# A change to a kernel

A Trainium2 kernel in raw Bass. Each change is traced through the code before it is run; then its result is given, and at the end why.

## The inputs

From the reference program:

~~~python
kernel_name = 'mk_adaln_ffn_d1_seqx_r4_737d5c'
~~~

The reference program's inputs, by name, type and shape:

~~~text
x: float32 [8, 256, 512]
cond_2048: float32 [8, 512]
L0_cond_W_emb: float32 [512, 1024]
L0_cond_b_emb: float32 [1024]
L0_cond_g_norm: float32 [512]
L0_cond_W_qkv: float32 [512, 1536]
L0_cond_g_q: float32 [32]
L0_cond_g_k: float32 [32]
L0_cond_W_out: float32 [512, 512]
L0_ffn_down_w: float32 [512, 256]
L0_ffn_down_b: float32 [256]
L0_ffn_up_w: float32 [256, 512]
L0_ffn_up_b: float32 [512]
L0_ffn_router_w: float32 [512, 8]
L0_ffn_router_b: float32 [8]
L0_ffn_shared_w1: float32 [256, 256]
L0_ffn_shared_b1: float32 [256]
L0_ffn_shared_w2: float32 [256, 256]
L0_ffn_shared_b2: float32 [256]
L0_ffn_core_w: float32 [512, 512]
L0_ffn_core_b: float32 [512]
L0_ffn_e0_w1: float32 [256, 256]
L0_ffn_e0_b1: float32 [256]
L0_ffn_e0_w2: float32 [256, 256]
L0_ffn_e0_b2: float32 [256]
L0_ffn_e1_w1: float32 [256, 512]
L0_ffn_e1_b1: float32 [512]
L0_ffn_e1_w2: float32 [512, 256]
L0_ffn_e1_b2: float32 [256]
L0_ffn_e2_w1: float32 [256, 768]
L0_ffn_e2_b1: float32 [768]
L0_ffn_e2_w2: float32 [768, 256]
L0_ffn_e2_b2: float32 [256]
L0_ffn_e3_w1: float32 [256, 1024]
L0_ffn_e3_b1: float32 [1024]
L0_ffn_e3_w2: float32 [1024, 256]
L0_ffn_e3_b2: float32 [256]
L0_ffn_e4_w1: float32 [256, 256]
L0_ffn_e4_b1: float32 [256]
L0_ffn_e4_w2: float32 [256, 256]
L0_ffn_e4_b2: float32 [256]
L0_ffn_e5_w1: float32 [256, 512]
L0_ffn_e5_b1: float32 [512]
L0_ffn_e5_w2: float32 [512, 256]
L0_ffn_e5_b2: float32 [256]
L0_ffn_e6_w1: float32 [256, 768]
L0_ffn_e6_b1: float32 [768]
L0_ffn_e6_w2: float32 [768, 256]
L0_ffn_e6_b2: float32 [256]
L0_ffn_e7_w1: float32 [256, 1024]
L0_ffn_e7_b1: float32 [1024]
L0_ffn_e7_w2: float32 [1024, 256]
L0_ffn_e7_b2: float32 [256]
~~~

## The kernel

This version passes the check below. Parts that the changes do not touch are left out, as marked.

~~~python
from contextlib import ExitStack
import concourse.bass as bass
from concourse import mybir
ALU = mybir.AluOpType
ACT = mybir.ActivationFunctionType
AX = mybir.AxisListType
F32 = mybir.dt.float32
F32R = mybir.dt.float32r
BF16 = mybir.dt.bfloat16
I32 = mybir.dt.int32
U32 = mybir.dt.uint32
P = 128
# ... lines 13 to 17 left out
class Sem:
    def __init__(self, sem):
        self.sem, self.count = sem, 0
    def inc(self, ins, by=1):
        ins.then_inc(self.sem, by)
        self.count += by
        return self.count
def adaln_moe_program(nc, a, out):
    x, cond = a["x"], a["cond"]
    NB, SEQ, D = x.shape
    L = a["down_w"].shape[1]
    E = len(HID)
    NT = NB * SEQ // P
    TB = SEQ // P
# ... lines 32 to 42 left out
    ST = 2 * P
    REGION = NB * SEQ + ST
    MAXT = 2 * NB * SEQ // ST + E
# ... lines 46 to 50 left out
    assert SEQ == 256 and D == 512 and L == 256 and DH == 32 and TB == 2
    xt_dram = x.rearrange("b (t p) d -> p (b t) d", p=P)
    out_dram = out.rearrange("b (t p) d -> p (b t) d", p=P)
    slots_dram = nc.dram_tensor("slots_scratch", [E * REGION, L], F32).ap()
    y_dram = nc.dram_tensor("y_scratch", [(MAXT + 1) * ST, L], F32).ap()
    ght_dram = nc.dram_tensor("ght_scratch", [P, NB, LC * SEQ], F32).ap()
    with ExitStack() as top:
        def sbt(name, shape, dt=F32, ctx=top):
            return ctx.enter_context(nc.sbuf_tensor(name, shape, dt))
        def sem(name):
            return top.enter_context(nc.semaphore(name))
        bank = {n: top.enter_context(nc.psum_tensor("ps_" + n, [P, 512], F32))
                for n in ("mm", "t0", "t1", "s0", "s1", "a0", "a1", "pv")}
        b_t, b_s, b_a = (bank["t0"], bank["t1"]), (bank["s0"], bank["s1"]), (bank["a0"], bank["a1"])
        b_mm, b_pv = bank["mm"], bank["pv"]
        resid = sbt("resid", [P, NT, D])
        ident = sbt("ident", [P, P])
        logits = sbt("logits", [P, NT, E])
        onehot = sbt("onehot", [P, 2, NT, E])
        slotf = sbt("slotf", [P, 2, NT])
        counts = sbt("counts", [P, E])
# ... lines 72 to 77 stand in the diff
            def pair(name, shape):
                return sb(name + "_hi", shape, F32R), sb(name + "_lo", shape, F32R)
# ... lines 80 to 82 left out
            w_down = pair("w_down", [P, KC, L])
# ... lines 84 to 89 left out
            k_tok = sb("k_tok", [P, TB, HEADS, QW], F32R)
            stacks = sb("stacks", [P, 8, 512], F32R)
# ... lines 92 to 107 stand in the diff
            sel = sb("sel", [P, HG, P], F32R)
            rden = sb("rden", [P, TB, HG])
# ... lines 110 to 112 left out
            ssx = sb("ssx", [P, NT])
            rx = sb("rx", [P, NT])
# ... lines 115 to 122 left out
            down_bias = sb("down_bias", [P, L])
# ... lines 124 to 136 left out
            def twice(n):
                return qkraw[:, n, :].rearrange("p (h d) -> p h d", d=DH).unsqueeze(2).to_broadcast([P, HEADS, 2, DH])
            d_x = [sem(f"d_x{b}") for b in range(NB)]
            d_small, d_wemb = sem("d_small"), [sem("d_wemb0"), sem("d_wemb1")]
            d_w = [sem("d_w0"), sem("d_w1")]
# ... lines 142 to 148 stand in the diff
            v_xs, e_xT, a_xaff, v_xT = sem("v_xs"), sem("e_xT"), sem("a_xaff"), sem("v_xT")
            e_qkv, a_mm = sem("e_qkv"), sem("a_mm")
# ... lines 151 to 154 left out
            e_ST, a_exp, e_PV, v_rden, v_norm = sem("e_ST"), sem("a_exp"), sem("e_PV"), sem("v_rden"), sem("v_norm")
            e_oT, a_of, v_oT = sem("e_oT"), sem("a_of"), sem("v_oT")
# ... lines 157 to 164 stand in the diff
            for c in range(KC):
# ... lines 166 to 178 left out
            def _(sp):
# ... lines 180 to 194 left out
                def load_part(n):
                    src, _, size = parts[n]
                    if n >= 2:
                        sp.wait_ge(v_wsplit.sem, n - 1 if n <= KC else n)
# ... lines 199 to 221 left out
                sp.dma_start(y_dram.rearrange("(n p) d -> p n d", p=P),
                             gh_tok[:, 0, :].unsqueeze(1).to_broadcast([P, (MAXT + 1) * ST // P, L])).then_inc(d_yzero, 16)
# ... lines 224 to 227 left out
                sp.wait_ge(d_yzero, 16)
            @block.gpsimd
            def _(pool):
                pc.inc(pool.memset(ident[:], 0.0))
                pool.wait_ge(p_const, 1)
                pc.inc(pool.affine_select(out=ident[:], in_=ident[:], compare_op=ALU.not_equal, fill=1.0,
                                          base=0, pattern=[[-1, P]], channel_multiplier=1))
                pc.inc(pool.memset(negmax_row[:].bitcast(F32), 0.0))
                pc.inc(pool.memset(gh_tok[:], 0.0))
                pc.inc(pool.memset(ones[:], 1.0))
                pool.wait_ge(p_const, 5)
                pc.inc(pool.affine_select(out=before[:], in_=ones[:], compare_op=ALU.is_gt, fill=0.0,
                                          base=0, pattern=[[1, P]], channel_multiplier=-1))
                pc.inc(pool.iota(iota_e[:], pattern=[[1, E + 1]], base=0, channel_multiplier=0,
                                 allow_small_or_imprecise_dtypes=True))
                pc.inc(pool.memset(chosen_sum[:, 0, :], 0.0))
# ... lines 244 to 258 stand in the diff
                        pool.wait_ge(a_mm, 6 * b + n + 1)
# ... lines 260 to 263 left out
                        pool.tensor_tensor(sq[:, n % 2, :], qkraw[:, n, :], qkraw[:, n, :], ALU.mult).then_inc(p_sq, 1)
                        if n % 2 == 0:
                            if n == 0 and b == 0:
                                pool.wait_ge(v_ada, 2)
                            pool.wait_ge(p_sq, 4 * b + n + 1)
# ... lines 269 to 278 stand in the diff
                    act.wait_ge(d_x[b], 16)
# ... lines 280 to 285 left out
                def split_hi(n):
                    act.wait_ge(d_w[n % 2], 16 * (n // 2 + 1))
                    _, (hi, _), size = parts[n]
                    a_wsplit.inc(act.activation(hi, stage_of(n)[:, 0:size], ACT.Copy))
# ... lines 290 to 298 left out
                def copy_chunk(b, n):
                    act.wait_ge(e_qkv, 6 * b + n + 1)
                    if n < 4:
                        act.activation(qkraw[:, n, :], b_mm[:], ACT.Copy).then_inc(a_mm, 1)
                    else:
                        act.activation(v_tok[:, n - 4, :, 0:DH], b_mm[:].rearrange("p (h d) -> p h d", d=DH),
                                       ACT.Copy).then_inc(a_mm, 1)
                def q_hi(b):
                    for n in range(4):
                        act.wait_ge(v_qn, 4 * b + n + 1)
                        act.activation(quarter(n, 0), twice(n), ACT.Copy).then_inc(a_qhi, 1)
# ... lines 310 to 312 left out
                def exp(b, h):
                    act.wait_ge(e_ST, HEADS * b + h + 1)
                    act.activation(att[:, h % 4, :], b_a[h % 2][:], ACT.Exp).then_inc(a_exp, 1)
# ... lines 316 to 321 left out
                act.wait_ge(v_wsplit.sem, W_QKV_PARTS)
                copy_chunk(0, 0)
                split_hi(W_QKV_PARTS)
                copy_chunk(0, 1)
                row_squares(2)
                row_squares(3)
# ... lines 328 to 339 stand in the diff
                x_affine(1)
                act.wait_ge(v_wsplit.sem, NPART)
                for b in range(NB):
                    for g in range(NG + 1):
# ... lines 344 to 349 left out
                        if g < NG and b + 1 < NB:
                            copy_chunk(b + 1, g)
# ... lines 352 to 354 left out
                    if b + 1 < NB:
                        copy_chunk(b + 1, 4)
                        q_hi(b + 1)
# ... lines 358 to 362 left out
                    if b + 1 < NB:
                        copy_chunk(b + 1, 5)
# ... lines 365 to 369 left out
                    for t in range(TB):
                        act.wait_ge(v_h, 2 * b + t + 1)
                        act.activation(gh_tok[:, t, :], gh_tok[:, t, :], ACT.Gelu).then_inc(a_gh, 1)
# ... lines 373 to 377 left out
            def _(dve):
                def step(ins):
                    dve.wait_ge(v_step.sem, v_step.inc(ins))
# ... lines 381 to 388 left out
                def split_lo(n):
                    dve.wait_ge(a_wsplit.sem, n + 1)
                    _, (hi, lo), size = parts[n]
                    v_wsplit.inc(dve.tensor_tensor(lo, stage_of(n)[:, 0:size], hi.bitcast(F32), ALU.subtract))
                def scale_x(b):
                    for t in range(TB):
                        i = b * TB + t
                        dve.tensor_scalar(xs[:, t * D:(t + 1) * D], resid[:, i, :], rx[:, i:i + 1], None,
                                          ALU.mult).then_inc(v_xs, 1)
                def split_x(b):
# ... lines 399 to 402 left out
                    dve.tensor_tensor(lo, xs[:], hi.bitcast(F32), ALU.subtract).then_inc(v_xT, 1)
                def sum_squares(b, n):
                    dve.wait_ge(p_sq, 4 * b + n + 1)
                    dve.tensor_reduce(ss[:, n, :], sq[:, n % 2, :].rearrange("p (h d) -> p h d", d=DH),
                                      AX.X, ALU.add).then_inc(v_ss, 1)
                def normalise_qk(b):
# ... lines 409 to 412 left out
                    for n in range(4):
                        q = qkraw[:, n, :].rearrange("p (h d) -> p h d", d=DH)
                        dve.tensor_tensor(q, q, rs[:, n, :].unsqueeze(2).to_broadcast([P, HEADS, DH]),
                                          ALU.mult).then_inc(v_qn, 1)
                    for n in range(4):
                        dve.wait_ge(a_qhi, 4 * b + n + 1)
                        dve.tensor_tensor(quarter(n, 1), twice(n), quarter(n, 0).bitcast(F32), ALU.subtract).then_inc(v_qlo, 1)
                def choose(b):
                    tiles = slice(b * TB, (b + 1) * TB)
                    dve.wait_ge(v_logits, b + 1)
                    for t in range(TB):
                        ins = dve.max(top8[:, t, :], logits[:, b * TB + t, :])
                        v_step.inc(ins)
                    dve.wait_ge(v_step.sem, v_step.count)
                    for t in range(TB):
                        v_step.inc(dve.max_index(idx8[:, t, :], top8[:, t, :], logits[:, b * TB + t, :]))
                    dve.wait_ge(v_step.sem, v_step.count)
                    step(dve.tensor_copy(idxf[:], idx8[:]))
                    if b >= 1:
                        step(dve.tensor_copy(chosen_sum[:, 0, :], chosen_sum[:, TB, :]))
                    for k in range(2):
                        v_step.inc(dve.tensor_tensor(onehot[:, k, tiles, :], iota_e[:, 0:E].unsqueeze(1).to_broadcast([P, TB, E]),
                                                     idxf[:, :, k:k + 1].to_broadcast([P, TB, E]), ALU.is_equal))
                    dve.wait_ge(v_step.sem, v_step.count)
                    step(dve.tensor_tensor(chosen[:], onehot[:, 0, tiles, :], onehot[:, 1, tiles, :], ALU.add))
                    for t in range(TB):
                        ins = dve.tensor_tensor(chosen_sum[:, t + 1, :], chosen_sum[:, t, :], chosen[:, t, :], ALU.add)
# ... lines 440 to 455 stand in the diff
                    dve.reciprocal(rden[:], pv[:, :, :, DH]).then_inc(v_rden, 1)
                    dve.wait_ge(v_rden, NG * b + g + 1)
                    for t in range(TB):
                        o = o_tok[:, t, g * HG * DH:(g + 1) * HG * DH].rearrange("p (j d) -> p j d", d=DH)
                        dve.tensor_tensor(o, pv[:, t, :, 0:DH], rden[:, t, :].unsqueeze(2).to_broadcast([P, HG, DH]),
                                          ALU.mult).then_inc(v_norm, 1)
                def row_max(b, h):
                    dve.wait_ge(e_S, HEADS * b + h + 1)
                    dve.tensor_reduce(rowmax[:, (h // HG) % 2, :, h % HG], b_s[h % 2][:].rearrange("p (t k) -> p t k", t=TB),
                                      AX.X, ALU.max).then_inc(v_max, 1)
                dve.wait_ge(e_condT, 1)
                dve.tensor_copy(condT[:], b_s[0][:, 0:KC * NB].rearrange("p (c b) -> p c b", b=NB)).then_inc(v_condT, 1)
# ... lines 468 to 474 left out
                step(dve.tensor_copy(rs_b[:], b_s[1][:, 0:64]))
                for c in range(1, KC):
                    step(dve.tensor_tensor(rs_b[:], rs_b[:], b_s[1][:, c * 64:(c + 1) * 64], ALU.add))
                ada = rs_b[:].rearrange("p (f b) -> p f b", b=NB)
                step(dve.tensor_tensor(aff_shift[:], ada[:, KC:, :], bemb_col[:, KC:].unsqueeze(2).to_broadcast([P, KC, NB]), ALU.add))
                step(dve.tensor_tensor(aff_scale[:], ada[:, 0:KC, :], bemb_col[:, 0:KC].unsqueeze(2).to_broadcast([P, KC, NB]), ALU.add))
                gn = gnorm_col[:].unsqueeze(2).to_broadcast([P, KC, NB])
                dve.scalar_tensor_tensor(out=aff_scale[:], in0=aff_scale[:], scalar=1.0, in1=gn,
                                         op0=ALU.add, op1=ALU.mult).then_inc(v_ada, 1)
                dve.scalar_tensor_tensor(out=gqk[:], in0=gqk[:], scalar=float(DH) ** -0.5, in1=gk_b[:],
                                         op0=ALU.mult, op1=ALU.mult).then_inc(v_ada, 1)
# ... lines 486 to 506 left out
                dve.wait_ge(a_ssx, NT)
                rsqrt(rx[:, 2 * TB:NT], rs_b[:, 0:NT - 2 * TB], ssx[:, 2 * TB:NT], D)
                for b in range(NB):
                    for g in range(NG + 1):
# ... lines 511 to 518 left out
                        if g < NG:
                            row_max(b, HG * g + HG - 1)
                            dve.wait_ge(e_mT, NG * b + g + 1)
# ... lines 522 to 528 stand in the diff
                            sum_squares(b + 1, g)
                    for i in range(2):
# ... lines 531 to 533 left out
                        dve.tensor_tensor(oT[1][:, i, :], o_f[:, i, :], oT[0][:, i, :].bitcast(F32), ALU.subtract).then_inc(v_oT, 1)
# ... lines 535 to 538 left out
                    for i in range(2):
                        dve.wait_ge(e_yT, 2 * b + i + 1)
                        dve.tensor_tensor(y_f[:, i, :], b_s[i][:], o_f[:, i, :], ALU.add).then_inc(v_y, 1)
                    for i in range(2):
                        dve.wait_ge(a_yhi, 2 * b + i + 1)
                        dve.tensor_tensor(yT[1][:, i, :], y_f[:, i, :], yT[0][:, i, :].bitcast(F32), ALU.subtract).then_inc(v_ylo, 1)
                    for i in range(2):
                        dve.wait_ge(a_gyhi, 2 * b + i + 1)
                        dve.tensor_tensor(gyT[1][:, i, :], gy_f[:, i, :], gyT[0][:, i, :].bitcast(F32), ALU.subtract).then_inc(v_gylo, 1)
                    for t in range(TB):
                        dve.wait_ge(e_down, TB * (b + 1))
                        if b >= 1:
                            dve.wait_ge(d_slots, 64 * b)
                        else:
                            dve.wait_ge(d_yzero, 16)
                        dve.tensor_tensor(gh_tok[:, t, :], b_a[0][:, t * L:(t + 1) * L], down_bias[:], ALU.add).then_inc(v_h, 1)
                    dve.wait_ge(e_router, b + 1)
                    dve.tensor_tensor(logits[:, b * TB:(b + 1) * TB, :], b_pv[:, 0:TB * E].rearrange("p (t e) -> p t e", e=E),
                                      router_bias[:].unsqueeze(1).to_broadcast([P, TB, E]), ALU.add).then_inc(v_logits, 1)
                    if b + 2 < NB:
                        split_x(b + 2)
                    for t in range(TB):
# ... lines 561 to 569 stand in the diff
                    pe.matmul(out_ap, lhs[0], rhs[0], start=first, stop=False)
                    pe.matmul(out_ap, lhs[0], rhs[1], start=False, stop=False)
# ... lines 572 to 585 left out
                def qkv(b, n, c):
# ... lines 587 to 592 left out
                    if b == 0 and n == 0:
                        pe.wait_ge(v_wsplit.sem, c + 1)
# ... lines 595 to 618 left out
                def scores(b, h):
# ... lines 620 to 625 left out
                    elif b >= 1:
                        pe.wait_ge(v_core, TB * b)
                    st = stacks[:, h % 8, :]
                    for t in range(TB):
                        mm = pe.matmul(b_s[h % 2][:, t * SEQ:(t + 1) * SEQ], st[:, t * P:(t + 1) * P], st[:, SEQ:2 * SEQ],
# ... lines 631 to 638 left out
                def scores_T(b, h):
# ... lines 640 to 649 left out
                    for k in range(TB):
                        o = b_a[h % 2][:, k * SEQ:(k + 1) * SEQ]
# ... lines 652 to 664 stand in the diff
                    if j == 0:
                        if g >= 1:
                            pe.wait_ge(v_norm, 2 * (NG * b + g))
                        else:
                            pe.wait_ge(a_mm, 6 * b + 6)
                            if b >= 1:
                                pe.wait_ge(v_slot, b)
                    for t in range(TB):
                        for k in range(TB):
                            o = (t * HG + j) * VW
                            mm = pe.matmul(b_pv[:, o:o + VW], att[:, h % 4, k * SEQ + t * P:k * SEQ + (t + 1) * P],
# ... lines 676 to 690 left out
                def y_T(b):
                    pe.wait_ge(v_oT, 4 * (b + 1))
                    if b == 0:
                        pe.wait_ge(v_wsplit.sem, W_OUT_PARTS)
# ... lines 695 to 701 left out
                def down_and_router(b):
                    pe.wait_ge(a_yhi, 2 * (b + 1))
                    pe.wait_ge(v_ylo, 2 * (b + 1))
                    if b == 0:
                        pe.wait_ge(v_wsplit.sem, W_DOWN_PARTS)
# ... lines 707 to 733 left out
                for c in range(KC):
                    mm = pe.transpose(b_s[0][:, c * NB:(c + 1) * NB], cond_row[:, c * P:(c + 1) * P], ident[0:NB, 0:NB])
                mm.then_inc(e_condT, 1)
                pe.wait_ge(v_condT, 1)
                for c in range(KC):
                    pe.wait_ge(d_wemb[c % 2], 16 * (c // 2 + 1))
                    for f in range(2 * KC):
                        mm = pe.matmul(b_s[1][:, c * 64 + f * NB:c * 64 + (f + 1) * NB], emb_stage[c % 2][:, f * P:(f + 1) * P],
# ... lines 742 to 748 left out
                for b in range(NB):
                    for g in range(NG + 1):
                        for j in range(HG):
# ... lines 752 to 759 left out
                                scores(b, h - 1)
# ... lines 761 to 767 stand in the diff
                            values(b, HG * g - 1)
# ... lines 769 to 779 left out
                        x_T(b + 2)
# ... lines 781 to 789 stand in the diff
            def pair(name, shape):
# ... lines 791 to 794 left out
            acc = sb("acc", [P, NT, L])
# ... lines 796 to 798 left out
            ghT_f = sb("ghT_f", [P, 2, QB * LC * SEQ])
# ... lines 800 to 806 stand in the diff
            sb1_col = sb("sb1_col", [P, HB])
            bias_out = sb("bias_out", [P, 2, D])
            w_up = pair("w_up", [P, LC * D])
            count_i = sb("count_i", [P, E], I32)
            tiles_f = sb("tiles_f", [P, E])
            first_f = sb("first_f", [P, E + 1])
            row_f = sb("row_f", [P, 3, E])
            route_i = sb("route_i", [P, 3, E + 1], I32)
            y_rows = sb("y_rows", [P, 2, NT])
            y_idx = sb("y_idx", [P, 2, NT], U32)
            picked = sb("picked2", [P, 2, NT, E])
            ex = sb("ex", [P, NT, E])
            gate = sb("gate", [P, 2, NT])
            zz = sb("zz", [P, 4, NT])
            gx = sb("gx", [P, NT, KX])
            corr_rhs = sb("corr_rhs", [KX, L])
            accT = pair("accT", [P, 2, LC * P])
            YR = 4
            y_got = ghT_f[:].rearrange("p q (r k l) -> p (q r) k l", r=YR // 2, k=2)
            gxT = wst[0][0:KX].rearrange("p k w n -> p (k w n)")[:, 0:NT * P]
            upst = wst[0][:, NBK[0]].rearrange("p w n -> p (w n)")
            assert LC * D == 2 * LC * BLK and NT * P <= NBK[2] * 2 * LC * BLK
# ... lines 829 to 832 left out
            pk, vk = Sem(sem("pk")), Sem(sem("vk"))
            v_tiles, v_rows, v_idx = sem("v_tiles"), sem("v_rows"), sem("v_idx")
            v_gate, a_gate, v_gates = sem("v_gate"), sem("a_gate"), sem("v_gates")
            a_whi, v_whi, p_wlo = sem("a_whi"), sem("v_whi"), sem("p_wlo")
            v_ghi, v_glo = sem("v_ghi"), sem("v_glo")
            e_h, a_gelu, v_hhi, v_hlo = sem("e_h"), sem("a_gelu"), sem("v_hhi"), sem("v_hlo")
# ... lines 839 to 849 stand in the diff
            def step_of(nb, k, hb):
# ... lines 851 to 857 left out
            def first_tiles(eng):
                eng.wait_ge(v_tiles, 1)
                return [0] + [eng.value_load(route_i[0:1, 0, e:e + 1], min_val=e, max_val=MAXT) for e in range(1, E + 1)]
            def rows(dram, first):
                return dram[bass.ds(first, ST), :].rearrange("(t p) d -> p t d", p=P)
# ... lines 863 to 870 left out
            def _(sp):
# ... lines 872 to 889 left out
                sp.dma_start(corr_rhs[2 * E:KX, :], a["s_b2"].unsqueeze(0)).then_inc(d_misc, 16)
                sp.dma_start(upst.rearrange("p (c n) -> p c n", c=LC),
                             a["up_w"].rearrange("(c p) n -> p c n", p=P)).then_inc(d_misc, 16)
# ... lines 893 to 898 stand in the diff
                    r = sp.value_load(route_i[0:1, 1, e:e + 1], min_val=e * REGION, max_val=(e + 1) * REGION - ST)
                    sp.dma_start(rows(slots_dram, r), y_slots[:]).then_inc(d_pad, 16)
                sp.wait_ge(d_pad, 16 * E)
                for e in range(E):
                    with sp.Fori(first[e], first[e + 1]) as T:
                        sp.wait_ge(e_x, T + 1)
                        sp.dma_start(x_slots[:], rows(slots_dram, nc.s_assert_within(
                            (T - first[e]) * ST + e * REGION, e * REGION, (e + 1) * REGION - ST,
                            skip_runtime_bounds_check_because="T is a tile of expert e, which has at most REGION // ST"))).then_inc(d_xs, 16)
                        sp.wait_ge(a_y, T * 2 + Y0)
                        sp.dma_start(rows(y_dram, T * ST), y_slots[:]).then_inc(d_y, 16)
                sp.wait_ge(e_x, first[E] + 1)
                sp.dma_start(x_slots[:], rows(slots_dram, 0)).then_inc(d_xs, 16)
                sp.wait_ge(a_y, first[E] * 2 + Y0)
                sp.dma_start(rows(y_dram, first[E] * ST), y_slots[:]).then_inc(d_y_last, 16)
                sp.wait_ge(d_y_last, 16)
                for e in range(E):
                    r = sp.value_load(route_i[0:1, 2, e:e + 1], min_val=ST, max_val=(MAXT + 1) * ST - 1)
                    sp.dma_start(corr_rhs[e:e + 1, :], y_dram[bass.ds(r, 1), :]).then_inc(d_m, 16)
                for i in range(NT):
                    sp.wait_ge(v_up, i + 1)
                    sp.dma_start(out_dram[:, i, :], resid[:, i, :]).then_inc(d_out, 16)
                sp.wait_ge(d_out, 16 * NT)
            @block.gpsimd
            def _(pool):
                pk.inc(pool.memset(y_slots[:], 0.0))
                pk.inc(pool.memset(gx[:, :, E:2 * E], 1.0))
                pk.inc(pool.memset(gx[:, :, 2 * E:KX], SHARED_SCALE))
                def split_lo(n, src, slot):
                    for w, hi_ready in ((0, a_whi), (1, v_whi)):
                        pool.wait_ge(hi_ready, n + 1)
                        pool.tensor_tensor(ring[1][:, slot, w, :], src[:, w, :], ring[0][:, slot, w, :].bitcast(F32),
                                           ALU.subtract).then_inc(p_wlo, 1)
# ... lines 932 to 937 stand in the diff
                pool.wait_ge(v_ulo, 1)
# ... lines 939 to 941 left out
                for e in range(2, E):
# ... lines 943 to 946 left out
                    if e == 4:
                        pool.wait_ge(d_misc, 16 * MISC)
                        pk.inc(pool.tensor_tensor(bias_out[:, 0, :], bias_out[:, 0, :], bias_out[:, 1, :], ALU.add))
                    if e >= 4:
                        pool.wait_ge(pk.sem, P_CONST + 1)
                        for i in range((e - 4) * NT // 4, (e - 3) * NT // 4):
                            pk.inc(pool.tensor_tensor(resid[:, i, :], resid[:, i, :], bias_out[:, 0, :], ALU.add))
                pool.wait_ge(v_idx, 1)
                pool.wait_ge(d_y_last, 16)
                for i in range(NT):
                    if i >= YR:
                        pool.wait_ge(v_sum, i - YR + 1)
                    for k in range(2):
                        pool.indirect_dma_start(
                            out=y_got[:, i % YR, k, :], out_offset=None, in_=y_dram,
                            in_offset=bass.IndirectOffsetOnAxis(ap=y_idx[:, k, i:i + 1], axis=0),
                            bounds_check=(MAXT + 1) * ST - 1, oob_is_err=True).then_inc(d_got[i % YR], 16)
            @block.scalar
            def _(act):
# ... lines 966 to 971 left out
                def gelu(bank_, k, hb, bias):
# ... lines 973 to 980 stand in the diff
                        for hb in range(HB):
# ... lines 982 to 987 left out
                    if u >= 1:
                        for tt in range(2):
# ... lines 990 to 997 stand in the diff
                for e in range(E):
# ... lines 999 to 1003 left out
                    with act.Fori(first[e], first[e + 1]) as T:
# ... lines 1005 to 1011 left out
                        act.wait_ge(d_y, T * 16 + 16)
# ... lines 1013 to 1018 stand in the diff
                        act.wait_ge(e_up, i - 1)
                    act.activation(accT[0][:, i % 2, :], bank[("t0", "t1")[i % 2]][:, 0:LC * P], ACT.Copy).then_inc(a_ahi, 1)
            @block.vector
            def _(dve):
                def step(ins):
                    dve.wait_ge(vk.sem, vk.inc(ins))
                def split_gh(q):
# ... lines 1026 to 1030 left out
                    dve.tensor_tensor(ghT[1][:, q % 2, :], ghT_f[:, q % 2, :], ghT[0][:, q % 2, :].bitcast(F32),
                                      ALU.subtract).then_inc(v_glo, 1)
# ... lines 1033 to 1036 left out
                def split_hid(k, hb, done, by):
                    dve.wait_ge(a_gelu, done)
                    dve.tensor_copy(hid[0][:, k % 2, hb, :], hid_f[:, k % 2, hb, :]).then_inc(v_hhi, by)
# ... lines 1040 to 1063 stand in the diff
                        step(dve.tensor_tensor(picked[:, k], onehot[:, k], row_f[:, 2, :].unsqueeze(1).to_broadcast([P, NT, E]), ALU.mult))
                    step(dve.tensor_reduce(y_rows[:], picked[:], AX.X, ALU.add))
                    step(dve.tensor_tensor(y_rows[:], y_rows[:], slotf[:], ALU.add))
                    dve.tensor_copy(y_idx[:], y_rows[:]).then_inc(v_idx, 1)
                def probabilities():
                    dve.wait_ge(a_gate, 1)
                    step(dve.tensor_reduce(zz[:, 0, :], ex[:], AX.X, ALU.add))
                    step(dve.reciprocal(zz[:, 1, :], zz[:, 0, :]))
                    dve.wait_ge(v_idx, 1)
                    step(dve.tensor_tensor(picked[:, 1], onehot[:, 1], ex[:], ALU.mult))
                    step(dve.tensor_reduce(zz[:, 2, :], picked[:, 1], AX.X, ALU.add))
                    step(dve.tensor_tensor(zz[:, 2, :], zz[:, 2, :], zz[:, 1, :], ALU.mult))
                    dve.tensor_tensor(zz[:, 2, :], zz[:, 2, :], zz[:, 1, :], ALU.subtract).then_inc(v_gate, 1)
                def gates():
                    dve.wait_ge(a_gate, 2)
                    step(dve.tensor_scalar(zz[:, 3, :], zz[:, 2, :], 1.0, None, ALU.add))
                    step(dve.reciprocal(gate[:, 0, :], zz[:, 3, :]))
                    step(dve.tensor_tensor(gate[:, 1, :], gate[:, 0, :], zz[:, 2, :], ALU.mult))
                    for k in range(2):
                        step(dve.tensor_tensor(picked[:, k], onehot[:, k], gate[:, k, :].unsqueeze(2).to_broadcast([P, NT, E]), ALU.mult))
                    step(dve.tensor_tensor(picked[:, 0], picked[:, 0], picked[:, 1], ALU.add))
                    dve.wait_ge(pk.sem, P_CONST)
                    dve.tensor_scalar(gx[:, :, 0:E], picked[:, 0], -1.0, 1.0, ALU.mult, ALU.add).then_inc(v_gates, 1)
                for u in range(NB):
# ... lines 1088 to 1094 stand in the diff
                        route()
# ... lines 1096 to 1103 stand in the diff
                for e in range(E):
                    if e + 1 < E:
# ... lines 1106 to 1109 left out
                    with dve.Fori(first[e], first[e + 1]) as T:
                        for k in range(nb):
                            for hb in range(HB):
# ... lines 1113 to 1118 stand in the diff
                    dve.wait_ge(e_gxT, q + 1)
                    dve.tensor_copy(gxT[:, q * 4 * P:(q + 1) * 4 * P], h_bank[q // 2][q % 2][0:KX, :]).then_inc(v_gxT, 1)
                for i in range(NT + 2):
                    if i < NT:
                        dve.wait_ge(d_got[i % YR], 32 * (i // YR + 1))
                        for k in range(2):
                            step(dve.scalar_tensor_tensor(out=acc[:, i, :], in0=y_got[:, i % YR, k, :], scalar=gate[:, k, i:i + 1],
                                                          in1=acc[:, i, :], op0=ALU.mult, op1=ALU.add))
                        dve.wait_ge(e_corr, i + 1)
                        dve.tensor_tensor(acc[:, i, :], acc[:, i, :], h_bank[0][i % 2][:, 0:L], ALU.add).then_inc(v_sum, 1)
                    if 1 <= i <= NT:
                        w = i - 1
                        dve.wait_ge(a_ahi, w + 1)
                        dve.tensor_tensor(accT[1][:, w % 2, :], bank[("t0", "t1")[w % 2]][:, 0:LC * P], accT[0][:, w % 2, :].bitcast(F32),
                                          ALU.subtract).then_inc(v_alo, 1)
                    if i >= 2:
                        w = i - 2
                        dve.wait_ge(e_up, w + 1)
                        if w == 0:
                            dve.wait_ge(pk.sem, P_RESID + NT)
                        dve.tensor_tensor(resid[:, w, :], resid[:, w, :], y_bank[0][w % 2][:], ALU.add).then_inc(v_up, 1)
            @block.tensor
            def _(pe):
                def terms(lhs, rhs):
                    return ((lhs[0], rhs[0]), (lhs[0], rhs[1]), (lhs[1], rhs[0]))
                def hidden(out_bank, slot, hb, x_by_feature):
# ... lines 1145 to 1148 left out
                    for i, (l, r) in enumerate(k_terms):
                        mm = pe.matmul(out_bank[:, 0:ST], l, r, start=i == 0, stop=i == len(k_terms) - 1)
                    return mm
                def output(banks, slot, parity, hb, first_of_tile, last_of_tile):
                    for tt in range(2):
                        lhs = [w[:, parity, hb, tt * P:(tt + 1) * P] for w in hid]
                        for i, (l, r) in enumerate(terms(lhs, [w[:, slot, 1, hb * L:(hb + 1) * L] for w in ring])):
                            mm = pe.matmul(banks[tt][:, 0:L], l, r, start=first_of_tile and i == 0, stop=last_of_tile and i == 2)
# ... lines 1157 to 1169 left out
                def x_T(ready):
                    pe.wait_ge(d_xs, ready)
                    for c in range(LC):
# ... lines 1173 to 1184 stand in the diff
                first = first_tiles(pe)
                pe.wait_ge(a_y, Y0)
                x_T(16)
                for e in range(E):
# ... lines 1189 to 1191 left out
                    def expert_hidden(T, k):
                        for hb in range(HB):
                            hidden(h_bank[k % 2][hb], slots[k], hb,
                                   lambda c: [w[:, c * ST:(c + 1) * ST] for w in xT]).then_inc(e_h, step_of(nb, k, hb))
                    with pe.Fori(first[e], first[e + 1]) as T:
                        pe.wait_ge(v_xlo, T + 1)
                        expert_hidden(T, 0)
                        for k in range(nb):
# ... lines 1200 to 1205 left out
                            for hb in range(HB):
                                pe.wait_ge(v_hlo, event(T, k, hb))
                                output(y_bank[0], slots[k], k % 2, hb, (k, hb) == (0, 0), (k, hb) == (nb - 1, HB - 1))
# ... lines 1209 to 1213 left out
                def corr(i):
                    if i >= 2:
                        pe.wait_ge(v_sum, i - 1)
                    pe.matmul(h_bank[0][i % 2][:, 0:L], gxT[:, i * P:(i + 1) * P], corr_rhs[:], start=True, stop=True).then_inc(e_corr, 1)
                pe.wait_ge(v_gxT, NT // 4)
# ... lines 1219 to 1250 left out
    E = len(HID)
# ... lines 1252 to 1270 left out
~~~

## The check

Each version is built for the chip and then run in the instruction-level simulator with its race detector on. The run must end, and the outputs must be finite and agree with the reference within bounds. A version can fail by a data race, a semaphore race, a deadlock, NaN or inf, wrong values, a read of memory that it has not written, or a refusal by the build. The simulator fills memory that was never written with NaN and refuses most reads of bytes that still belong to an earlier tile.

## Change 1, to the kernel above

~~~diff
--- before.py
+++ after.py
@@ -72,6 +72,43 @@
         region0 = sbt("region0", [P, E])
         iota_e = sbt("iota_e", [P, E + 1])
         slot_idx = sbt("slot_idx", [P, 2, NT], U32)
+        gh_tok = sbt("gh_tok", [P, TB, L])
+        before = sbt("before", [P, P], BF16)
+        ones = sbt("ones", [P, P], BF16)
+        chosen = sbt("chosen", [P, TB, E], BF16)
+        chosen_sum = sbt("chosen_sum", [P, TB + 1, E], BF16)
+        rank = sbt("rank", [P, TB, E])
+        picked_slot = sbt("picked_slot", [P, 2, TB, E])
+        v_step = Sem(sem("v_step"))
+        v_chosen, e_rank, v_slot, d_slots = sem("v_chosen"), sem("e_rank"), sem("v_slot"), sem("d_slots")
+        def ranks(pe, b, to):
+            pe.wait_ge(v_chosen, b + 1)
+            for t in range(TB):
+                o = to[:, t * E:(t + 1) * E]
+                pe.matmul(o, before[:], chosen[:, t, :], start=True, stop=False)
+                mm = pe.matmul(o, ones[:], chosen_sum[:, t, :], start=False, stop=True)
+            mm.then_inc(e_rank, 1)
+        def place(dve, b, ranks_at):
+            def step(ins):
+                dve.wait_ge(v_step.sem, v_step.inc(ins))
+            dve.wait_ge(e_rank, b + 1)
+            step(dve.tensor_tensor(rank[:], ranks_at[:, 0:TB * E].rearrange("p (t e) -> p t e", e=E),
+                                   region0[:].unsqueeze(1).to_broadcast([P, TB, E]), ALU.add))
+            tiles = slice(b * TB, (b + 1) * TB)
+            for k in range(2):
+                v_step.inc(dve.tensor_tensor(picked_slot[:, k, :, :], onehot[:, k, tiles, :], rank[:], ALU.mult))
+            dve.wait_ge(v_step.sem, v_step.count)
+            step(dve.tensor_reduce(slotf[:, :, tiles], picked_slot[:], AX.X, ALU.add))
+            dve.tensor_copy(slot_idx[:, :, tiles], slotf[:, :, tiles]).then_inc(v_slot, 1)
+        def scatter(pool, b):
+            pool.wait_ge(v_slot, b + 1)
+            for t in range(TB):
+                for k in range(2):
+                    i = b * TB + t
+                    pool.indirect_dma_start(
+                        out=slots_dram, out_offset=bass.IndirectOffsetOnAxis(ap=slot_idx[:, k, i:i + 1], axis=0),
+                        in_=gh_tok[:, t, :], in_offset=None, bounds_check=E * REGION - 1,
+                        oob_is_err=True).then_inc(d_slots, 16)
         with ExitStack() as ph:
             def sb(name, shape, dt=F32):
                 return sbt(name, shape, dt, ph)
@@ -92,16 +129,9 @@
             att = sb("att", [P, 4, 512])
             v_tok = sb("v_tok", [P, TB, HEADS, VW])
             o_tok = xs[:].rearrange("p (t d) -> p t d", d=D)
-            gh_tok = sb("gh_tok", [P, TB, L])
-            before = sb("before", [P, P], BF16)
-            ones = sb("ones", [P, P], BF16)
-            chosen = sb("chosen", [P, TB, E], BF16)
-            chosen_sum = sb("chosen_sum", [P, TB + 1, E], BF16)
             top8 = sb("top8", [P, TB, 8])
             idx8 = sb("idx8", [P, TB, 8], U32)
             idxf = sb("idxf", [P, TB, 8])
-            rank = sb("rank", [P, TB, E])
-            picked = sb("picked", [P, 2, TB, E])
             ght = sq[:, 1, :]
             negmax_row = sb("negmax_row", [P, 2, SEQ], F32R)
             rowmax = sb("rowmax", [P, 2, TB, HG])
@@ -142,7 +172,7 @@
             d_ght = sem("d_ght")
             p_const = sem("p_const")
             pc = Sem(p_const)
-            v_step, v_wsplit, a_wsplit = Sem(sem("v_step")), Sem(sem("v_wsplit")), Sem(sem("a_wsplit"))
+            v_wsplit, a_wsplit = Sem(sem("v_wsplit")), Sem(sem("a_wsplit"))
             a_ssx = sem("a_ssx")
             e_condT, e_ada = sem("e_condT"), sem("e_ada")
             v_condT, v_ada = sem("v_condT"), sem("v_ada")
@@ -157,8 +187,7 @@
             e_yT, v_y, a_yhi, v_ylo, a_gy, a_gyhi, v_gylo = (
                 sem("e_yT"), sem("v_y"), sem("a_yhi"), sem("v_ylo"), sem("a_gy"), sem("a_gyhi"), sem("v_gylo"))
             e_down, v_h, a_gh, e_router, v_logits = sem("e_down"), sem("v_h"), sem("a_gh"), sem("e_router"), sem("v_logits")
-            v_chosen, e_rank, v_slot, d_slots, d_yzero = sem("v_chosen"), sem("e_rank"), sem("v_slot"), sem("d_slots"), sem("d_yzero")
-            e_count = sem("e_count")
+            d_yzero = sem("d_yzero")
             e_core, v_core, e_ghT, a_ghT = sem("e_core"), sem("v_core"), sem("e_ghT"), sem("a_ghT")
             parts = []
             wq_dram = a["w_qkv"].rearrange("(c p) n -> p c n", p=P)
@@ -244,15 +273,6 @@
                 assert pc.count == P_CONSTS
                 pool.wait_ge(e_ada, KC)
                 pc.inc(pool.memset(v_tok[:, :, :, DH:VW], 1.0))
-                def scatter(b):
-                    pool.wait_ge(v_slot, b + 1)
-                    for t in range(TB):
-                        for k in range(2):
-                            i = b * TB + t
-                            pool.indirect_dma_start(
-                                out=slots_dram, out_offset=bass.IndirectOffsetOnAxis(ap=slot_idx[:, k, i:i + 1], axis=0),
-                                in_=gh_tok[:, t, :], in_offset=None, bounds_check=E * REGION - 1,
-                                oob_is_err=True).then_inc(d_slots, 16)
                 g_b = gqk[:].unsqueeze(1).to_broadcast([P, HEADS, DH])
                 for b in range(NB):
                     for n in range(4):
@@ -269,10 +289,8 @@
                             q = qkraw[:, n, :].rearrange("p (h d) -> p h d", d=DH)
                             pool.tensor_tensor(q, q, g_b, ALU.mult).then_inc(p_gq, 1)
                         if n == 1 and b >= 2:
-                            scatter(b - 2)
-                for b in range(NB - 2, NB):
-                    scatter(b)
-                pool.wait_ge(d_slots, 16 * 2 * NT)
+                            scatter(pool, b - 2)
+                scatter(pool, NB - 2)
             @block.scalar
             def _(act):
                 def row_squares(b):
@@ -328,12 +346,12 @@
                 copy_chunk(0, 2)
                 split_hi(W_OUT_PARTS)
                 copy_chunk(0, 3)
-                q_hi(0)
                 act.wait_ge(p_const, P_VONES)
                 copy_chunk(0, 4)
+                copy_chunk(0, 5)
+                q_hi(0)
                 row_squares(4)
                 row_squares(5)
-                copy_chunk(0, 5)
                 split_hi(W_CORE_PARTS)
                 row_squares(6)
                 row_squares(7)
@@ -440,16 +458,6 @@
                         if t < TB - 1:
                             step(ins)
                     ins.then_inc(v_chosen, 1)
-                def place(b):
-                    dve.wait_ge(e_rank, b + 1)
-                    step(dve.tensor_tensor(rank[:], b_pv[:, 0:TB * E].rearrange("p (t e) -> p t e", e=E),
-                                           region0[:].unsqueeze(1).to_broadcast([P, TB, E]), ALU.add))
-                    tiles = slice(b * TB, (b + 1) * TB)
-                    for k in range(2):
-                        v_step.inc(dve.tensor_tensor(picked[:, k, :, :], onehot[:, k, tiles, :], rank[:], ALU.mult))
-                    dve.wait_ge(v_step.sem, v_step.count)
-                    step(dve.tensor_reduce(slotf[:, :, tiles], picked[:], AX.X, ALU.add))
-                    dve.tensor_copy(slot_idx[:, :, tiles], slotf[:, :, tiles]).then_inc(v_slot, 1)
                 def norm(b, g):
                     dve.wait_ge(e_PV, NG * b + g + 1)
                     pv = b_pv[:, 0:TB * HG * VW].rearrange("p (t j w) -> p t j w", t=TB, w=VW)
@@ -522,7 +530,7 @@
                             dve.tensor_scalar(negmax_row[0:HG, g % 2, :], b_t[0][0:HG, 0:SEQ], -1.0, None,
                                               ALU.mult).then_inc(v_mrow, 1)
                         if g == 0 and b >= 1:
-                            place(b - 1)
+                            place(dve, b - 1, b_pv)
                         if g >= 1:
                             norm(b, g - 1)
                         if g < NG and b + 1 < NB:
@@ -561,9 +569,6 @@
                         dve.wait_ge(e_core, TB * b + t + 1)
                         dve.tensor_tensor(resid[:, b * TB + t, :], resid[:, b * TB + t, :], b_s[t][:], ALU.add).then_inc(v_core, 1)
                     choose(b)
-                place(NB - 1)
-                dve.wait_ge(e_count, 1)
-                step(dve.tensor_copy(counts[:], b_s[0][:, 0:E]))
             @block.tensor
             def _(pe):
                 def three(out_ap, lhs, rhs, first, last):
@@ -652,13 +657,6 @@
                         pe.matmul(o, st[:, SEQ + k * P:SEQ + (k + 1) * P], st[:, 0:SEQ], start=True, stop=False)
                         mm = pe.matmul(o, sel[:, j, :], negmax_row[:, g % 2, :], start=False, stop=True)
                     mm.then_inc(e_ST, 1)
-                def ranks(b):
-                    pe.wait_ge(v_chosen, b + 1)
-                    for t in range(TB):
-                        o = b_pv[:, t * E:(t + 1) * E]
-                        pe.matmul(o, before[:], chosen[:, t, :], start=True, stop=False)
-                        mm = pe.matmul(o, ones[:], chosen_sum[:, t, :], start=False, stop=True)
-                    mm.then_inc(e_rank, 1)
                 def values(b, h):
                     g, j = h // HG, h % HG
                     pe.wait_ge(a_exp, HEADS * b + h + 1)
@@ -761,7 +759,7 @@
                             if g >= 1 and j >= 1:
                                 values(b, h - HG - 1)
                             if b >= 1 and (g, j) == (0, 1):
-                                ranks(b - 1)
+                                ranks(pe, b - 1, b_pv)
                         if g < NG:
                             scores(b, HG * g + HG - 1)
                         if g >= 1:
@@ -781,9 +779,6 @@
                     down_and_router(b)
                     core(b)
                     gh_T(b)
-                ranks(NB - 1)
-                pe.wait_ge(v_core, NT)
-                pe.matmul(b_s[0][:, 0:E], ones[:], chosen_sum[:, TB, :], start=True, stop=True).then_inc(e_count, 1)
         with ExitStack() as ph:
             def sb(name, shape, dt=F32):
                 return sbt(name, shape, dt, ph)
@@ -800,7 +795,8 @@
             ghT = pair("ghT", [P, 2, QB * LC * SEQ])
             hid_f = sb("hid_f", [P, 2, HB, ST])
             hid = pair("hid", [P, 2, HB, ST])
-            x_slots = sb("x_slots", [P, 2, L])
+            x_slots = gh_tok
+            assert ST == TB * P
             xT = pair("x_T", [P, LC * ST])
             y_slots = sb("y_slots", [P, 2, L])
             b1_col = sb("b1_col", [P, NEB * HB])
@@ -839,11 +835,13 @@
             e_y, a_y = sem("e_y"), sem("a_y")
             e_x, a_xhi, v_xlo = sem("e_x"), sem("a_xhi"), sem("v_xlo")
             a_uhi, v_ulo = sem("a_uhi"), sem("v_ulo")
+            e_count, v_count = sem("e_count"), sem("v_count")
             e_gxT, v_gxT, e_corr, v_sum = sem("e_gxT"), sem("v_gxT"), sem("e_corr"), sem("v_sum")
             e_aT, a_ahi, v_alo, e_up, v_up = sem("e_aT"), sem("a_ahi"), sem("v_alo"), sem("e_up"), sem("v_up")
             h_bank = ((bank["mm"], bank["pv"]), (bank["t0"], bank["t1"]))
             y_bank = ((bank["s0"], bank["s1"]), (bank["a0"], bank["a1"]))
             x_bank = bank["a1"]
+            count_bank = bank["a0"]
             H0, Y0, PER_TILE = NB * HB, NB * 2, MAXB * HB
             def event(T, k, hb):
                 return T * PER_TILE + (H0 + k * HB + hb + 1)
@@ -893,6 +891,7 @@
                 load_gh(2)
                 load_gh(3)
                 first = first_tiles(sp)
+                sp.wait_ge(d_slots, 16 * 2 * NT)
                 sp.wait_ge(v_rows, 1)
                 sp.wait_ge(pk.sem, P_ZERO)
                 for e in range(E):
@@ -932,6 +931,7 @@
                 def expert_lo(e):
                     for k in range(NBK[e]):
                         split_lo(1 + B0[e] + k, wst[e % 2][:, k], (B0[e] + k) % RING)
+                scatter(pool, NB - 1)
                 split_lo(0, wst[1][:, MAXB - 1], SHARED_SLOT)
                 expert_lo(0)
                 expert_lo(1)
@@ -973,8 +973,6 @@
                     return act.activation(hid_f[:, k % 2, hb, :], bank_[:, 0:ST], ACT.Gelu, bias=bias)
                 act.wait_ge(d_ws, 32)
                 split_w1(0, wst[1][:, MAXB - 1], SHARED_SLOT)
-                act.wait_ge(v_gate, 1)
-                act.activation(ex[:], ex[:], ACT.Exp).then_inc(a_gate, 1)
                 act.wait_ge(d_misc, 16 * MISC)
                 for u in range(NB + 1):
                     if u < NB:
@@ -990,8 +988,6 @@
                             act.wait_ge(e_y, (u - 1) * 2 + tt + 1)
                             act.activation(acc[:, (u - 1) * 2 + tt, :], y_bank[(u - 1) % 2][tt][:, 0:L], ACT.Copy,
                                            scale=SHARED_SCALE).then_inc(a_y, 1)
-                act.wait_ge(v_gate, 2)
-                act.activation(zz[:, 2, :], zz[:, 2, :], ACT.Exp).then_inc(a_gate, 1)
                 first = first_tiles(act)
                 act.wait_ge(e_x, 2)
                 act.activation(xT[0][:], x_bank[:], ACT.Copy).then_inc(a_xhi, 1)
@@ -1013,6 +1009,9 @@
                         for tt in range(2):
                             act.wait_ge(e_y, T * 2 + (Y0 + tt + 1))
                             act.activation(y_slots[:, tt, :], y_bank[0][tt][:, 0:L], ACT.Copy).then_inc(a_y, 1)
+                act.activation(ex[:], ex[:], ACT.Exp).then_inc(a_gate, 1)
+                act.wait_ge(v_gate, 2)
+                act.activation(zz[:, 2, :], zz[:, 2, :], ACT.Exp).then_inc(a_gate, 1)
                 for i in range(NT):
                     act.wait_ge(e_aT, i + 1)
                     if i >= 2:
@@ -1040,24 +1039,31 @@
                     dve.wait_ge(v_hhi, done)
                     dve.tensor_tensor(hid[1][:, k % 2, hb, :], hid_f[:, k % 2, hb, :], hid[0][:, k % 2, hb, :].bitcast(F32),
                                       ALU.subtract).then_inc(v_hlo, by)
-                step(dve.tensor_copy(count_i[:], counts[:]))
-                step(dve.tensor_single_scalar(count_i[:], count_i[:], ST.bit_length() - 1, ALU.logical_shift_right))
-                step(dve.tensor_copy(tiles_f[:], count_i[:]))
-                step(dve.tensor_scalar(first_f[:, 0:1], counts[:, 0:1], 0.0, None, ALU.mult))
-                for e in range(E):
-                    step(dve.scalar_tensor_tensor(out=first_f[:, e + 1:e + 2], in0=tiles_f[:, e:e + 1], scalar=1.0,
-                                                  in1=first_f[:, e:e + 1], op0=ALU.add, op1=ALU.add))
-                dve.tensor_copy(route_i[:, 0, :], first_f[:]).then_inc(v_tiles, 1)
-                step(dve.tensor_reduce(zz[:, 0, :], logits[:], AX.X, ALU.max))
-                dve.tensor_tensor(ex[:], logits[:], zz[:, 0, :].unsqueeze(2).to_broadcast([P, NT, E]), ALU.subtract).then_inc(v_gate, 1)
                 dve.wait_ge(d_ws, 32)
                 dve.tensor_copy(ring[0][:, SHARED_SLOT, 1, :], wst[1][:, MAXB - 1, 1, :]).then_inc(v_whi, 1)
+                place(dve, NB - 1, count_bank)
                 split_gh(0)
-                step(dve.tensor_tensor(row_f[:, 0, :], region0[:], counts[:], ALU.add))
-                step(dve.tensor_scalar(row_f[:, 2, :], first_f[:, 0:E], 1.0, float(ST), ALU.add, ALU.mult))
-                step(dve.tensor_tensor(row_f[:, 1, :], row_f[:, 2, :], counts[:], ALU.add))
-                dve.tensor_copy(route_i[:, 1:3, 0:E], row_f[:, 0:2, :]).then_inc(v_rows, 1)
                 split_gh(1)
+                def tiles():
+                    dve.wait_ge(e_count, 1)
+                    dve.tensor_copy(counts[:], count_bank[:, TB * E:(TB + 1) * E]).then_inc(v_count, 1)
+                    dve.wait_ge(v_count, 1)
+                    step(dve.tensor_copy(count_i[:], counts[:]))
+                    step(dve.tensor_single_scalar(count_i[:], count_i[:], ST.bit_length() - 1, ALU.logical_shift_right))
+                    step(dve.tensor_copy(tiles_f[:], count_i[:]))
+                    step(dve.tensor_scalar(first_f[:, 0:1], counts[:, 0:1], 0.0, None, ALU.mult))
+                    for e in range(E):
+                        step(dve.scalar_tensor_tensor(out=first_f[:, e + 1:e + 2], in0=tiles_f[:, e:e + 1], scalar=1.0,
+                                                      in1=first_f[:, e:e + 1], op0=ALU.add, op1=ALU.add))
+                    dve.tensor_copy(route_i[:, 0, :], first_f[:]).then_inc(v_tiles, 1)
+                    step(dve.tensor_tensor(row_f[:, 0, :], region0[:], counts[:], ALU.add))
+                    step(dve.tensor_scalar(row_f[:, 2, :], first_f[:, 0:E], 1.0, float(ST), ALU.add, ALU.mult))
+                    step(dve.tensor_tensor(row_f[:, 1, :], row_f[:, 2, :], counts[:], ALU.add))
+                    dve.tensor_copy(route_i[:, 1:3, 0:E], row_f[:, 0:2, :]).then_inc(v_rows, 1)
+                def logits_down():
+                    step(dve.tensor_reduce(zz[:, 0, :], logits[:], AX.X, ALU.max))
+                    dve.tensor_tensor(ex[:], logits[:], zz[:, 0, :].unsqueeze(2).to_broadcast([P, NT, E]),
+                                      ALU.subtract).then_inc(v_gate, 1)
                 def route():
                     step(dve.tensor_tensor(row_f[:, 2, :], row_f[:, 2, :], region0[:], ALU.subtract))
                     for k in range(2):
@@ -1088,7 +1094,10 @@
                     for hb in range(HB):
                         split_hid(u, hb, u * HB + hb + 1, 1)
                     if u == 0:
+                        tiles()
                         expert_w2(0)
+                    if u == 1:
+                        logits_down()
                     if u in (1, 3):
                         split_gh(u // 2 + 2)
                     if u == 4:
@@ -1096,8 +1105,6 @@
                     if u == 5:
                         dve.wait_ge(a_uhi, 1)
                         dve.tensor_tensor(w_up[1][:], upst, w_up[0][:].bitcast(F32), ALU.subtract).then_inc(v_ulo, 1)
-                    if u == 6:
-                        probabilities()
                 first = first_tiles(dve)
                 dve.wait_ge(a_xhi, 1)
                 dve.tensor_tensor(xT[1][:], x_bank[:], xT[0][:].bitcast(F32), ALU.subtract).then_inc(v_xlo, 1)
@@ -1113,6 +1120,7 @@
                                 split_hid(k, hb, event(T, k, hb), step_of(nb, k, hb))
                         dve.wait_ge(a_xhi, T + 2)
                         dve.tensor_tensor(xT[1][:], x_bank[:], xT[0][:].bitcast(F32), ALU.subtract).then_inc(v_xlo, 1)
+                probabilities()
                 gates()
                 dve.wait_ge(p_wlo, 2 * (1 + NEB))
                 for q in range(NT // 4):
@@ -1173,12 +1181,16 @@
                         for t in range(2):
                             mm = pe.transpose(x_bank[:, c * ST + t * P:c * ST + (t + 1) * P], x_slots[:, t, c * P:(c + 1) * P], ident[:])
                     mm.then_inc(e_x, 1)
+                ranks(pe, NB - 1, count_bank)
+                pe.matmul(count_bank[:, TB * E:(TB + 1) * E], ones[:], chosen_sum[:, TB, :], start=True, stop=True).then_inc(e_count, 1)
                 shared_hidden(0)
                 for u in range(NB):
                     if u + 1 < NB:
                         shared_hidden(u + 1)
                     if u >= 2:
                         pe.wait_ge(a_y, 2 * (u - 1))
+                    elif u == 1:
+                        pe.wait_ge(v_count, 1)
                     for hb in range(HB):
                         pe.wait_ge(v_hlo, u * HB + hb + 1)
                         output(y_bank[u % 2], SHARED_SLOT, u % 2, hb, hb == 0, hb == HB - 1)
~~~

### Trace

1. Hunks in order.
 - Top scope: `gh_tok`, `before`, `ones`, `chosen`, `chosen_sum`, `rank` and `picked_slot` now outlive phase 1. `ranks`, `place` and `scatter` become shared helpers. `v_step`, `v_chosen`, `e_rank`, `v_slot` and `d_slots` move up.
 - Phase 1 Pool: the last `scatter` and the final `d_slots` wait go.
 - Phase 1 ACT: `copy_chunk(0, 5)` moves ahead, `q_hi(0)` moves back.
 - Phase 1 DVE and PE: the last `place`, the last `ranks` and the counts matmul and copy go.
 - Phase 2 buffers: `x_slots = gh_tok`, `count_bank = bank["a0"]`, new `e_count` and `v_count`.
 - Phase 2 SP: new wait on `d_slots`. Pool: `scatter(pool, NB - 1)`.
 - Phase 2 ACT: the two gate exponentials move after the expert loop and `wait_ge(v_gate, 1)` goes.
 - Phase 2 DVE: `place`, `tiles()` and `logits_down()` are placed anew; `probabilities()` moves after the experts.
 - Phase 2 PE: `ranks` and the count matmul go into `count_bank`, with a wait on `v_count` at u == 1.

2. Scatter coverage. In phase 1 the loop scatters b-2 for b = 2..NB-1, so 0..NB-3; then NB-2; phase 2 does NB-1. That is 2*TB = 4 DMAs a batch, 64 counts each, in all 64*NB. SP waits `16 * 2 * NT` = 32*2*NB = 64*NB. The counts agree.

3. Can a scatter still read `gh_tok` while DVE overwrites it? For b = NB-1, DVE has `dve.wait_ge(d_slots, 64 * b)` = 64*(NB-1), met only once scatters 0..NB-2 have all landed. `place(dve, NB-2, b_pv)` runs at b = NB-1, g = 0, before that wait, so Pool can issue the scatter. There is neither an overwrite nor a cycle.

4. `x_slots` aliases `gh_tok`. Its phase 2 writers are the SP loads into `x_slots[:]`, all after `sp.wait_ge(d_slots, 16 * 2 * NT)` on the same queue. The last scatter has finished reading by then. The shape [P, 2, L] equals [P, TB, L]. The pad writes and slot reads in DRAM follow that same wait, so the scattered rows are in place.

5. `q_hi(0)` after `copy_chunk(0, 5)`. Could chunk 5 need `a_qhi`? `copy_chunk` waits on `e_qkv` 6, and Pool's work on chunks 0..3 needs only `a_mm`, which rises earlier. The PE order of the six chunks is left out. The printed lines show no dependence of chunk 5 on `a_qhi`.

6. Phase 2 start, PE: `ranks(pe, NB - 1, count_bank)` waits `v_chosen` NB, raised in phase 1. It writes columns 0 to TB*E-1 = 0 to 2E-1 of a0 with four matmuls. Only the last raises `e_rank` to NB; matmuls complete in order, so this covers them. The second tile's start flag clears bits after tile 0's pair is complete, so its sums stay.

7. The next PE instruction is `pe.matmul(count_bank[:, TB * E:(TB + 1) * E], ones[:], chosen_sum[:, TB, :], start=True, stop=True).then_inc(e_count, 1)`. It has no wait in front. It writes columns 2E to 3E-1 of the same bank a0 on all 128 partitions.

8. DVE at that moment: after `wait_ge(d_ws, 32)` and a ring copy, `place(dve, NB - 1, count_bank)` does `dve.wait_ge(e_rank, b + 1)` and then reads `ranks_at[:, 0:TB * E]`, columns 0 to 2E-1 of a0. Does anything put the count matmul before or after this read? `e_rank` is raised by the matmul before it. `e_count` is awaited only in `tiles()`, at u == 0, after `place`. `v_count` guards the u == 1 output, not this matmul. `d_ws` is a weight load and says nothing of PE. So a TensorE write and a VectorE read of one bank, in the same quadrants, are unordered.

9. Do disjoint columns excuse it? The Trainium skill's page "PSUM — Partial Sum Buffer" says two engines on one bank and quadrant at once raise a collision even at disjoint columns, and that the guard must be by bank. The surrounding code keeps that rule: for each half of `b_a[0]` DVE waits `e_down` at `TB * (b + 1)`, the full count, before reading even half 0. The removed version had ranks in `b_pv` and counts in `b_s[0]`, two banks. The new placement joins them, so the conflict is real.

10. Later users of a0: the u = 1 output writes `y_bank[1][0]` after `pe.wait_ge(v_count, 1)`, and `v_count` follows both the `place` read and the counts copy on DVE. That side closes. For liveness, `tiles()` follows `split_hid(0, ...)`, which needs only `shared_hidden(0)`; PE reaches u == 1 after output 0, which needs `v_hlo` from the same splits. No cycle shows.

11. The removed `v_gate` 1 wait on ACT. `logits_down()` writes `ex` at DVE u == 1, and its last instruction raises `v_gate`. ACT reaches Exp after awaiting `e_y` for u up to NB-1; those outputs needed `v_hlo` from DVE splits later than `logits_down`. VectorE is strict FIFO, so the ordering holds transitively through a later DVE completion. The counts are right: `probabilities()` awaits `a_gate` 1 and raises `v_gate` to 2, ACT awaits 2, and `gates()` awaits `a_gate` 2.

12. Route data. `tiles()` now writes `route_i` row 0, then rows 1 and 2; `route()` comes at u == 4, after `row_f` and `slotf` are complete. Pool's `scatter` awaits `v_slot` NB, raised by `place` before any DVE wait that could depend on Pool's later splits. `v_step` counts continue from phase 1 in trace order. The new operands are PSUM reads by DVE and SBUF indices for Pool's indirect DMA, both legal. Phase 2 space grows by small tiles while `x_slots` is dropped; the total cannot be formed.

13. Weighing. The transfers across the phase boundary close. What stays open is the count matmul against the rank read in a0, met at the start of phase 2. No semaphore orders the pair on any schedule, though its detection depends on bank-level checking. The values would otherwise be right, since the bytes are disjoint. The forecast is a PSUM bank conflict reported as a race.

Verdict before the run: it fails with a data race (chance of passing: 36 in 100).

### Result

The version failed with a data race.

~~~text
PsumBankConflict: PSUM bank conflict (core 0): DVE READ(ps_a0) and the earlier PE WRITE(ps_a0) both use PSUM bank 5, partitions 0-31, and nothing orders them: the earlier instruction is PE instruction #3493 and engine DVE is only synchronized with PE instructions through #3492.
Prior Instruction I-9666 :  PE Matmult out=[dt.float32@ps_a0_set+16:[[512, 128], [1, 8]]] in=[dt.bfloat16@chosen_sum_set+16:[[24, 128], [1, 8]], dt.bfloat16@ones_set:[[128, 128], [1, 128]]] start_tensor_calc=True stop_tensor_calc=True tile_size=(128, 128) tile_position=(0, 0)  update:S[e_count]++1
Current Instruction I-8831 : DVE TensorTensor wait:S[e_rank]>=8 out=[dt.float32@rank_set:[[16, 128], [1, 16]]] in=[dt.float32@ps_a0_set:[[512, 128], [1, 16]], dt.float32@region0_set:[[8, 128], [0, 2], [1, 8]]] op=AluOpType.add  update:S[v_step]++1
~~~

## Trying a fix

Steps 7 to 9 of the trace found this fault: PE #3493, the `e_count` matmul, against the DVE add that waits `e_rank` >= 8, hence PE only through #3492. The `place` read must follow the count matmul; waiting `e_count` there keeps `count_bank` and PE order.

~~~diff
--- before.py
+++ after.py
@@ -1042,4 +1042,5 @@
                 dve.wait_ge(d_ws, 32)
                 dve.tensor_copy(ring[0][:, SHARED_SLOT, 1, :], wst[1][:, MAXB - 1, 1, :]).then_inc(v_whi, 1)
+                dve.wait_ge(e_count, 1)
                 place(dve, NB - 1, count_bank)
                 split_gh(0)
~~~

`e_count` is raised by the last PE write to `ps_a0` before u == 1, so the rank read and the counts copy both follow it, and `v_count` still holds back the next write. The count matmul needs nothing from phase 2 DVE, so no cycle arises. Its start flag clears bits, leaving the rank data. The remaining risk is a hidden fault later in phase 2, such as the gate chain without its `v_gate` 1 wait; passing is likelier. Chance of passing: 77 in 100.

The patched version passed the check.

The run confirms the added `dve.wait_ge(e_count, 1)`; the patched version was not run on a chip. The patch cures the fault and keeps the change, giving up only the overlap of the count matmul with the rank read. The cause says the read "must follow the count matmul", which is too strong: a count matmul held until after the read, or a second bank, would also do. The same wait in `tiles()` is now redundant.

## Why change 1 failed

The deciding rule is that two engines on one PSUM bank and quadrant need an order even when their columns are disjoint. The Trainium skill's page "PSUM — Partial Sum Buffer" gives it. Before the change, ranks used `b_pv` and the counts used `b_s[0]` behind `pe.wait_ge(v_core, NT)`. No run on a chip is given, but by that page an overlap in time raises `PSUM_COLLISION` and the colliding read can return wrong data, so a chip is exposed too.

The trace in hindsight. The forecast was right, and by the real cause. Steps 7 and 8 decided it, and step 9 supplied the bank rule. Two side remarks are too strong. Step 5 says that Pool's work on chunks 0..3 "needs only `a_mm`", while the printed lines also wait on `v_ada` and `p_sq`; neither is `a_qhi`, so its conclusion is untouched. Step 10 says that `split_hid(0, ...)` "needs only `shared_hidden(0)`", while `split_hid` waits on `a_gelu`, so the Gelu on ACT must have run too; the patched version keeps that order and ends, so no cycle lies there. The result settles the doubt in step 13 about bank-level checking: the message names the shared bank and partitions 0-31, although columns 0 to 15 and 16 to 23 are disjoint. Step 5 rested on the left-out PE order of the QKV chunks, and step 12 formed no space total; the patched version keeps both parts and passes. No second fault showed.

To carry over. When matmul results that sat in two PSUM banks are packed into one, check that each access by another engine is ordered against every matmul that writes that bank in the same quadrants, not just the one that wrote its columns.
